# A change to a kernel

A Trainium2 kernel in raw Bass. Each change is traced through the code before it is run; then its result is given, and at the end why.

## The inputs

From the reference program:

~~~python
kernel_name = 'mk_vit_tower_d1_tok_img512_r4_a38f97'
~~~

The reference program's inputs, by name, type and shape:

~~~text
x: float32 [128, 64, 64, 3]
L0_tok_conv_w: float32 [16, 16, 15, 128]
L0_tok_conv_b: float32 [128]
L0_tok_gamma: float32 [128]
L0_tok_beta: float32 [128]
L0_tok_dense_w: float32 [128, 128]
L0_tok_dense_b: float32 [128]
L0_attn_wq: float32 [128, 128]
L0_attn_bq: float32 [128]
L0_attn_wk: float32 [128, 128]
L0_attn_bk: float32 [128]
L0_attn_wv: float32 [128, 128]
L0_attn_bv: float32 [128]
L0_attn_wg: float32 [128, 128]
L0_attn_bg: float32 [128]
L0_ffn_gate_w: float32 [64, 128]
L0_ffn_w1: float32 [64, 128, 64]
L0_ffn_w3: float32 [64, 128, 64]
L0_ffn_w2: float32 [64, 64, 128]
L0_ffn_sw1: float32 [128, 128]
L0_ffn_sw3: float32 [128, 128]
L0_ffn_sw2: float32 [128, 128]
~~~

## The kernel

This version passes the check below. Parts that the changes do not touch are left out, as marked.

~~~python
from contextlib import ExitStack
import numpy as np
import concourse.bass as bass
from concourse import mybir
F32 = mybir.dt.float32
BF16 = mybir.dt.bfloat16
I32 = mybir.dt.int32
U32 = mybir.dt.uint32
ALU = mybir.AluOpType
ACT = mybir.ActivationFunctionType
AX = mybir.AxisListType
P = 128
IMAGES, SIDE, CH = 128, 64, 3
PATCH = 16
GRID = SIDE // PATCH
T = GRID * GRID
TOKENS = IMAGES * T
NT = TOKENS // P
TG = 4
NG = NT // TG
GN = TG * P
TS = 2
NS = NT // TS
LATE = 5
GB = IMAGES // NG
KP = PATCH * PATCH * CH
NCH = KP // P
EDGE = PATCH * CH
HEADS = 8
HD = P // HEADS
QM = 4
NE = 64
TOPK = 2
CAP = 256
HID = 64
BLK = 128
EG = 4
NEG = NE // EG
NOV = 32
BIG = 1 << 20
LN_TOK, LN = 1e-3, 1e-5
ROUTE_SCALE = 2.5
ROWS = NE * CAP + NOV * BLK
assert (TOKENS * TOPK) // (BLK + 1) < NOV
def constants():
    ident = np.eye(P, dtype=np.float32)
    center = ident - np.float32(1.0 / P)
    gam = (1.0 - 2.0 ** (-5.0 - np.arange(HEADS, dtype=np.float32))).astype(np.float32)
    j, i = np.arange(P)[:, None], np.arange(P)[None, :]
    keep = (j // T == i // T) & (j >= i)
    decay = np.zeros((P, HEADS, P), np.float32)
# ... lines 52 to 54 left out
    before = (j < i).astype(np.float32)
# ... lines 56 to 60 left out
NC_CONST = 3 * P + 2 * NE + QM + HEADS * P
def tower(nc, xp, xe, wp, we, sq, w13, w2, vecs, rows, cst, out):
    ctx = ExitStack()
    with ctx:
        def sb(name, shape, dt=F32):
            return ctx.enter_context(nc.sbuf_tensor(name, shape, dt))
        def sem(name):
            return ctx.enter_context(nc.semaphore(name))
        buf = nc.dram_tensor("expert_rows", (ROWS, P), F32, kind="Internal").ap()
        C = sb("C", [P, NC_CONST])
# ... lines 71 to 75 left out
        head = C[:, 3 * P + 2 * NE:3 * P + 2 * NE + QM]
        decay = C[:, 3 * P + 2 * NE + QM:NC_CONST]
        V = sb("V", [P, 5])
        conv_b, gamma, beta, bq, bk = (V[:, n:n + 1] for n in range(5))
        R = sb("R", [P, 3 * P])
        vg_bias, dense_bias = R[:, 0:2 * P], R[:, 2 * P:3 * P]
        SQ = sb("SQ", [P, 8 * P + NE])
        dw, wq, wk, wvg, s1, s3, s2, gw = (SQ[:, a:b] for a, b in (
            (0, P), (P, 2 * P), (2 * P, 3 * P), (3 * P, 5 * P), (5 * P, 6 * P), (6 * P, 7 * P),
            (7 * P, 8 * P), (8 * P, 8 * P + NE)))
        WP = sb("WP", [P, 2, 5, NCH // 2, P])
        W = sb("W", [P, NCH, P])
        WE = sb("WE", [2 * EDGE, 2, P])
        gdw = sb("gdw", [P, P])
        WD = sb("WD", [P, P])
        betab = sb("betab", [P, P])
        cvec = sb("cvec", [P, P])
        bqm = sb("bqm", [P, QM])
        before = sb("before", [P, P], BF16)
        ones = sb("ones", [P, P], BF16)
        mhalf = sb("mhalf", [P, 1])
        FILLR = 16
        fill = sb("fill", [P, FILLR, P])
        XR = 8
        X = sb("X", [P, 2, NCH, GN])
        XE = sb("XE", [2 * EDGE, 2, 2, GN])
# ... lines 102 to 110 left out
        qm = sb("qm", [P, 2, QM, P])
        kT = sb("kT", [P, 2, 2, P])
        vg = sb("vg", [P, 4, 2 * P])
        ST = sb("ST", [P, 2, HEADS, P])
# ... lines 115 to 122 left out
        OH = sb("OH", [P, 4, TOPK, NE], BF16)
# ... lines 124 to 131 left out
        NW = 6
        NY = 4
# ... lines 134 to 138 left out
        hT = sb("hT", [P, 2, EG, BLK])
        ys = sb("ys", [P, NY, EG, P])
        shg = sb("shg", [P, TS * P])
        shT = sb("shT", [P, TS, P])
        ovv = sb("ovv", [P, NE])
        ovw = sb("ovw", [P, NE])
        ovl = sb("ovl", [P, NOV])
        ovf = sb("ovf", [P, NOV])
        ovrow = sb("ovrow", [P, NOV], I32)
        ovexp = sb("ovexp", [P, NOV], I32)
        ovm = sb("ovm", [P, NOV])
        ova = sb("ova", [P, NOV])
        ovc = sb("ovc", [P, 8])
        ovs = sb("ovs", [P, 1])
        ovn = sb("ovn", [P, 1], I32)
        pr = X[:, :, :, :].rearrange("p a c n -> p (a c n)")[:, 0:NT * TOPK * P].rearrange(
            "p (t k d) -> p t k d", t=NT, k=TOPK)
        bank = [ctx.enter_context(nc.psum_tensor(f"bank{n}", [P, 512], F32)) for n in range(8)]
        CONV, A, TR, QK, VG, S0, S1, O = bank
        XT = A, S1
        GU = bank[2:4]
        Y = bank[4:6]
        SH1, SH3 = CONV[:, 0:TS * P], CONV[:, TS * P:2 * TS * P]
        c_in, v_in, r_in, sq_in, we_in = sem("c_in"), sem("v_in"), sem("r_in"), sem("sq_in"), sem("we_in")
        wp_in = [sem("wp_in0"), sem("wp_in1")]
        x_in = [[sem(f"x_in{n}_{part}") for part in range(3)] for n in range(2)]
        filled_tile, filled, pr_zeroed = sem("filled_tile"), sem("filled"), sem("pr_zeroed")
        spare_filled = sem("spare_filled")
        ones_set, kT_zeroed = sem("ones_set"), sem("kT_zeroed")
        w_ready, wd_in_ready, wd_ps, wd_ready, cvec_ready, bqm_ready, before_ready = (sem(n) for n in (
            "w_ready", "wd_in_ready", "wd_ps", "wd_ready", "cvec_ready", "bqm_ready", "before_ready"))
        conv_ps, yT_ready = sem("conv_ps"), sem("yT_ready")
        y_ps, ystat, r1_ready, h_ready, hstat, r2_ready = (sem(n) for n in (
            "y_ps", "ystat", "r1_ready", "h_ready", "hstat", "r2_ready"))
        xn_ready, xnT_ps, xnT_ready = sem("xn_ready"), sem("xnT_ps"), sem("xnT_ready")
        qk_ps, vg_ps, qk_ready, vg_ready, g_ready = (sem(n) for n in (
            "qk_ps", "vg_ps", "qk_ready", "vg_ready", "g_ready"))
        s_ps, st_ready, av_ps, av_read, h2stat, r3_ready, h2_ready = (sem(n) for n in (
            "s_ps", "st_ready", "av_ps", "av_read", "h2stat", "r3_ready", "h2_ready"))
        xf_ready, x2T_ps, x2T_ready, lg_ps, th_ready, oh_ready = (sem(n) for n in (
            "xf_ready", "x2T_ps", "x2T_ready", "lg_ps", "th_ready", "oh_ready"))
        acc_ready, pos_ps, pos_read, slot_ready = (sem(n) for n in (
            "acc_ready", "pos_ps", "pos_read", "slot_ready"))
        sent = [sem(f"sent{n}") for n in range(XR)]
        dve_step, pool_step = sem("dve_step"), sem("pool_step")
        count_ps, list_ready = sem("count_ps"), sem("list_ready")
        xb_in = [sem(f"xb_in{n}") for n in range(NW + 1)]
        ew_in = [sem(f"ew_in{n}") for n in range(NW + 1)]
        xbT_ps, xbT_ready, gu_ps, gs_ready, hT_ready, ey_ps, ys_ready = (sem(n) for n in (
            "xbT_ps", "xbT_ready", "gu_ps", "gs_ready", "hT_ready", "ey_ps", "ys_ready"))
        put = [sem(f"put{n}") for n in range(NY)]
        sh_ps, shg_ready, shT_ready, so_ps, so_ready = (sem(n) for n in (
            "sh_ps", "shg_ready", "shT_ready", "so_ps", "so_ready"))
        pr_in = [sem(f"pr_in{n}") for n in range(NS)]
        fin_ready, stored = sem("fin_ready"), sem("stored")
        block = ctx.enter_context(nc.Block())
        NB = NEG + 1
        OVER = NEG - NY
        def group(i):
            return i if i < OVER else i - 1
        def loaded(i):
            return (NW, EG) if i == OVER else (group(i) % NW, group(i) // NW + 1)
        def run_before(g):
            return g + 1 if g < OVER else g + 2
        def stores(i):
            return sum(EG if j == OVER else 1 for j in range(i % NY, min(i, NB), NY))
        MORE = NOV // EG - 1
        LAST = NT + 5
        SHARED = [TG * (NG - 1) - 1 + p for p in range(LATE)]
        assert all(i >= TS * p + TS + 3 for p, i in enumerate(SHARED)) and SHARED[-1] + 1 < LAST
        FILLS = NE * CAP // P // FILLR
        SPARES = NOV * BLK // P // FILLR
        assert FILLS * FILLR * P == NE * CAP and SPARES * FILLR * P == NOV * BLK
        def first_blocks(g):
            return buf[g * EG * CAP:(g + 1) * EG * CAP].rearrange("(e s) w -> s e w", e=EG)[0:BLK]
        @block.sync
        def _(sp):
            HC = NCH // 2
            def load_group(g):
                if g >= 2:
                    sp.wait_ge(conv_ps, g - 1)
                for n in range(2):
                    if g == 0:
                        sp.dma_start(WP[:, n], wp[n]).then_inc(wp_in[n], 16)
                    sp.dma_start(X[:, g % 2, n * HC:(n + 1) * HC], xp[g, :, n * HC:(n + 1) * HC]
                                 ).then_inc(x_in[g % 2][n], 16)
                sp.dma_start(XE[:, g % 2], xe[g]).then_inc(x_in[g % 2][2], 16)
            load_group(0)
            sp.dma_start(WE[:, :, :], we.rearrange("(c k) d -> k c d", k=2 * EDGE)).then_inc(we_in, 16)
            sp.dma_start(V[:, :], vecs).then_inc(v_in, 16)
            sp.dma_start(SQ[:, :], sq).then_inc(sq_in, 16)
            sp.dma_start(C[:, :], cst).then_inc(c_in, 16)
            sp.dma_start(R[:, :], rows.partition_broadcast(P)).then_inc(r_in, 16)
            load_group(1)
            sp.wait_ge(filled_tile, 1)
            main = buf[0:NE * CAP].rearrange("(p r) w -> p r w", p=P)
            spare = buf[NE * CAP:].rearrange("(p r) w -> p r w", p=P)
            for n in range(FILLS):
                if n == 3:
                    load_group(2)
                sp.dma_start(main[:, n * FILLR:(n + 1) * FILLR], fill[:, :, :]).then_inc(filled, 16)
            load_group(3)
            for n in range(SPARES):
                sp.dma_start(spare[:, n * FILLR:(n + 1) * FILLR], fill[:, :, :]).then_inc(spare_filled, 16)
            def load_weights(g):
                if g >= NW:
                    sp.wait_ge(ey_ps, run_before(g - NW))
                sp.dma_start(w13s[:, g % NW], w13[g * EG:(g + 1) * EG].rearrange("e d n -> d e n")
                             ).then_inc(ew_in[g % NW], 16)
                sp.dma_start(w2s[HID:P, g % NW], w2[g * EG:(g + 1) * EG].rearrange("e d n -> d e n")
                             ).then_inc(ew_in[g % NW], 16)
            def load_rows(g):
                if g >= NW:
                    sp.wait_ge(xbT_ps, run_before(g - NW))
                sp.dma_start(xb[:, g % NW], first_blocks(g)).then_inc(xb_in[g % NW], 16)
            def load_overflow(n, e):
                row = sp.value_load(ovrow[0:1, bass.ds(n * EG + e, 1)], min_val=0,
                                    max_val=NE * CAP + (NOV - 1) * BLK)
                sp.dma_start(xb[:, NW, e], buf[bass.ds(row, BLK), :]).then_inc(xb_in[NW], 16)
                exp = sp.value_load(ovexp[0:1, bass.ds(n * EG + e, 1)], min_val=0, max_val=NE - 1)
                sp.dma_start(w13s[:, NW, e],
                             w13[bass.ds(exp, 1)].rearrange("e d n -> (e d) n")).then_inc(ew_in[NW], 16)
                sp.dma_start(w2s[HID:P, NW, e],
                             w2[bass.ds(exp, 1)].rearrange("e d n -> (e d) n")).then_inc(ew_in[NW], 16)
            for q in range(NW):
                load_weights(q)
            for n in range(XR):
                sp.wait_ge(sent[n], 16 * TOPK * (NT // XR))
            for q in range(NW):
                load_rows(q)
            sp.wait_ge(list_ready, 1)
            sp.wait_ge(spare_filled, 16 * SPARES)
            for g in range(NW, NEG):
                if (g - NW) % 2 == 0 and (g - NW) // 2 < EG:
                    load_overflow(0, (g - NW) // 2)
                load_weights(g)
                load_rows(g)
            more = sp.value_load(ovn[0:1, 0:1], min_val=0, max_val=NOV // EG - 1)
            for n in range(MORE):
                with sp.If(more > n):
                    sp.wait_ge(ey_ps, NB + n)
                    for e in range(EG):
                        load_overflow(n + 1, e)
            ov = out.rearrange("(t p) d -> p t d", p=P)
            for p in range(NS):
                sp.wait_ge(fin_ready, p + 1)
                sp.dma_start(ov[:, p * TS:(p + 1) * TS], h[:, p * TS:(p + 1) * TS]).then_inc(stored, 16)
            sp.wait_ge(stored, 16 * NS)
        @block.tensor
        def _(pe):
            HC = NCH // 2
            def conv(g, j):
                if j % HC == 0:
                    pe.wait_ge(x_in[g % 2][j // HC], 16 * (g // 2 + 1))
                    if g == 0 and j < NCH:
                        pe.wait_ge(w_ready, j // HC + 1)
                    if g == 0 and j == NCH:
                        pe.wait_ge(we_in, 16)
                if j == 0 and g >= 1:
                    pe.wait_ge(yT_ready, g)
                if j < NCH:
                    w, x = W[:, j], X[:, g % 2, j]
                else:
                    w, x = WE[:, j - NCH], XE[:, g % 2, j - NCH]
                mm = nc.tensor.matmul(CONV[:, :], w, x, start=(j == 0), stop=(j == NCH + 1))
                if j == NCH + 1:
                    mm.then_inc(conv_ps, 1)
            def embed(t):
                pe.wait_ge(yT_ready, t // TG + 1)
                if t >= 1:
                    pe.wait_ge(h_ready, t)
                y = yT[:, t // TG % 2, t % TG * P:(t % TG + 1) * P]
                nc.tensor.transpose(A[:, 0:P], y, ident)
                nc.tensor.matmul(A[:, P:2 * P], y, WD[:, :], start=True, stop=True).then_inc(y_ps, 1)
            def turn_xn(t):
                pe.wait_ge(xn_ready, t + 1)
                if t >= 4:
                    pe.wait_ge(x2T_ready, t - 3)
                nc.tensor.transpose(TR[:, 0:P], xn[:, t % 2], ident).then_inc(xnT_ps, 1)
            def project(t):
                pe.wait_ge(xnT_ready, t + 1)
                if t >= 1:
                    pe.wait_ge(qk_ready, t)
                nc.tensor.matmul(QK[:, 0:P], wq, xnT[:, t % 2], start=True, stop=True)
                nc.tensor.matmul(QK[:, P:2 * P], wk, xnT[:, t % 2], start=True, stop=True).then_inc(qk_ps, 1)
                if t >= 1:
                    pe.wait_ge(vg_ready, t)
                nc.tensor.matmul(VG[:, 0:2 * P], xnT[:, t % 2], wvg, start=True, stop=True).then_inc(vg_ps, 1)
            def scores(t):
                pe.wait_ge(qk_ready, t + 1)
                if t >= 1:
                    pe.wait_ge(st_ready, 2 * t)
                for n, s in enumerate((S0, S1)):
                    mm = nc.tensor.matmul(s[:, :], kT[:, t % 2, n], qm[:, t % 2].rearrange("p a i -> p (a i)"),
                                          start=True, stop=True)
                mm.then_inc(s_ps, 1)
            def attend(t, n):
                if n == 0:
                    pe.wait_ge(vg_ready, t + 1)
                    if t >= 2:
                        pe.wait_ge(th_ready, t - 1)
                pe.wait_ge(st_ready, 2 * t + n + 1)
                for hh in range(n * QM, (n + 1) * QM):
                    mm = nc.tensor.matmul(O[:, hh * HD:(hh + 1) * HD], ST[:, t % 2, hh],
                                          vg[:, t % 4, hh * HD:(hh + 1) * HD], start=True, stop=True)
                if n == 1:
                    mm.then_inc(av_ps, 1)
            def places(t):
                pe.wait_ge(oh_ready, t + 1)
# ... lines 348 to 350 left out
                if t >= 1:
                    pe.wait_ge(acc_ready, t)
                pe.wait_ge(av_read, min(t + 3, NT))
                pe.wait_ge(th_ready, t + 1)
                for k in range(TOPK):
                    mm = nc.tensor.matmul(O[:, 0:NE], before[:, :], OH[:, t % 4, k],
                                          start=(k == 0), stop=(t == 0 and k == TOPK - 1))
                if t >= 1:
                    mm = nc.tensor.matmul(O[:, 0:NE], ones[:, :], acc[:, t % 3], start=False, stop=True)
                mm.then_inc(pos_ps, 1)
            def turn_xf(t):
                pe.wait_ge(xf_ready, t + 1)
                pe.wait_ge(xnT_ready, min(t + 4, NT))
                nc.tensor.transpose(TR[:, 0:P], xrow[:, t % XR], ident).then_inc(x2T_ps, 1)
            def logits(t):
                pe.wait_ge(x2T_ready, t + 1)
                if t >= 1:
                    pe.wait_ge(pos_read, t)
                pe.wait_ge(av_read, min(t + 2, NT))
                nc.tensor.matmul(O[:, 0:NE], x2T[:, t], gw, start=True, stop=True).then_inc(lg_ps, 1)
            def shared_up(p):
                pe.wait_ge(x2T_ready, TS * (p + 1))
                if p == 0:
                    pe.wait_ge(yT_ready, NG)
                else:
                    pe.wait_ge(so_ready, p)
                x = x2T[:, p * TS:(p + 1) * TS].rearrange("p t n -> p (t n)")
                nc.tensor.matmul(SH1, s1, x, start=True, stop=True)
                nc.tensor.matmul(SH3, s3, x, start=True, stop=True).then_inc(sh_ps, 1)
            def shared_down(p):
                pe.wait_ge(shT_ready, p + 1)
                for n in range(TS):
                    mm = nc.tensor.matmul(SH1[:, n * P:(n + 1) * P], shT[:, n], s2, start=True, stop=True)
                mm.then_inc(so_ps, 1)
            for j in range(NCH + 2):
                conv(0, j)
            pe.wait_ge(c_in, 16)
            pe.wait_ge(sq_in, 16)
            pe.wait_ge(wd_in_ready, 1)
            nc.tensor.matmul(QK[:, 0:P], center, gdw[:, :], start=True, stop=True)
            nc.tensor.matmul(VG[:, 0:P], betab[:, :], dw, start=True, stop=True).then_inc(wd_ps, 1)
            pe.wait_ge(wd_ready, 1)
            pe.wait_ge(cvec_ready, 1)
            def conv_step(i, n):
                g, j = (i + 1) // TG + 1, 2 * ((i + 1) % TG) + n
                if i == 0:
                    conv(g, n)
                if g < NG:
                    conv(g, j)
            embed(0)
            for i in range(LAST):
                if 0 <= i - 2 < NT:
                    scores(i - 2)
                if 0 <= i - 4 < NT:
                    turn_xf(i - 4)
                if 0 <= i - 3 < NT:
                    attend(i - 3, 0)
                if i - 1 in SHARED:
                    shared_down(SHARED.index(i - 1))
                if 0 <= i - 1 < NT:
                    project(i - 1)
                if 0 <= i - 3 < NT:
                    attend(i - 3, 1)
                conv_step(i, 0)
                if i in SHARED:
                    shared_up(SHARED.index(i))
# ... lines 417 to 426 left out
            pe.wait_ge(pos_read, NT)
            nc.tensor.matmul(O[:, 0:NE], ones[:, :], acc[:, NT % 3], start=True, stop=True).then_inc(count_ps, 1)
            def turn_rows(q, u, v=0, first=False, back=2):
                if not first:
                    pe.wait_ge(xbT_ready, q - back + 1)
                for e in range(EG):
                    mm = nc.tensor.transpose(XT[u][:, e * BLK:(e + 1) * BLK], xb[:, v, e], ident)
                mm.then_inc(xbT_ps, 1)
            def gate_up(q, u, v=0, first=False, back=2):
                if not first:
                    pe.wait_ge(hT_ready, q - back + 1)
                pe.wait_ge(xbT_ready, q + 1)
                for e in range(EG):
                    mm = nc.tensor.matmul(GU[u][:, e * BLK:(e + 1) * BLK], w13s[:, v, e], xbT[:, u, e],
                                          start=True, stop=True)
                mm.then_inc(gu_ps, 1)
            def down(q, u, v=0, first=False, back=2):
                if not first:
                    pe.wait_ge(ys_ready, q - back + 1)
                pe.wait_ge(hT_ready, q + 1)
                for e in range(EG):
                    mm = nc.tensor.matmul(Y[u][:, e * P:(e + 1) * P], hT[HID:P, u, e], w2s[HID:P, v, e],
                                          start=True, stop=True)
                mm.then_inc(ey_ps, 1)
            for i in range(NB + 2):
                if i < NB:
# ... lines 453 to 474 left out
        def _(act):
            def evac_y(g):
                act.wait_ge(conv_ps, g + 1)
                if g == 0:
                    act.wait_ge(v_in, 16)
                if g >= 2:
                    act.wait_ge(y_ps, TG * (g - 1))
                nc.scalar.activation(yT[:, g % 2].rearrange("d (b p) -> d b p", p=T),
                                     CONV[:, :].rearrange("d (p b) -> d b p", p=T),
                                     ACT.Identity, bias=conv_b).then_inc(yT_ready, 1)
            def evac_xn(t):
                act.wait_ge(xnT_ps, t + 1)
                if t >= 2:
                    act.wait_ge(vg_ps, t - 1)
                nc.scalar.activation(xnT[:, t % 2], TR[:, 0:P], ACT.Copy).then_inc(xnT_ready, 1)
            def evac_qk(t):
# ... lines 491 to 494 left out
                if t >= 2:
                    act.wait_ge(s_ps, t - 1)
                for m in range(QM):
                    nc.scalar.activation(qm[:, t % 2, m], QK[:, 0:P], ACT.Identity,
                                         bias=bqm[:, m:m + 1], scale=head[:, m:m + 1])
                for n in range(2):
                    own = slice(n * P // 2, (n + 1) * P // 2)
                    ins = nc.scalar.activation(kT[own, t % 2, n], QK[own, P:2 * P], ACT.Identity, bias=bk[own])
                ins.then_inc(qk_ready, 1)
            def gates(t):
                act.wait_ge(vg_ready, t + 1)
                nc.scalar.activation(vg[:, t % 4, P:2 * P], vg[:, t % 4, P:2 * P], ACT.Silu).then_inc(g_ready, 1)
            def evac_xf(t):
                act.wait_ge(x2T_ps, t + 1)
                nc.scalar.activation(x2T[:, t], TR[:, 0:P], ACT.Copy).then_inc(x2T_ready, 1)
            def tanhs(t):
                act.wait_ge(lg_ps, t + 1)
                if t >= 2:
                    act.wait_ge(oh_ready, t - 1)
                nc.scalar.activation(th[:, t % 2], O[:, 0:NE], ACT.Tanh, scale=0.5).then_inc(th_ready, 1)
            def shared_gate(p):
                act.wait_ge(sh_ps, p + 1)
                if p >= 1:
                    act.wait_ge(shT_ready, p)
                nc.scalar.activation(shg[:, :], SH1, ACT.Silu).then_inc(shg_ready, 1)
# ... lines 520 to 536 left out
            def evac_rows(q, u, v=0, first=False, back=2):
                act.wait_ge(xbT_ps, q + 1)
                if not first:
                    act.wait_ge(gu_ps, q - back + 1)
                nc.scalar.activation(xbT[:, u].rearrange("p e s -> p (e s)"), XT[u][:, :], ACT.Copy
                                     ).then_inc(xbT_ready, 1)
            def gate(q, u, v=0, first=False, back=2):
                act.wait_ge(gu_ps, q + 1)
                if not first:
                    act.wait_ge(hT_ready, q - back + 1)
                nc.scalar.activation(gs[HID:P, u], GU[u][0:HID, :], ACT.Silu).then_inc(gs_ready, 1)
            for i in range(NB + 1):
                if i < NB:
                    evac_rows(i, i % 2, first=i < 2)
                if 0 <= i - 1 < NB:
                    gate(i - 1, (i - 1) % 2, first=i - 1 < 2)
            for p in range(LATE, NS):
                shared_gate(p)
            more = act.value_load(ovn[0:1, 0:1], min_val=0, max_val=NOV // EG - 1)
            for n in range(MORE):
                with act.If(more > n):
                    evac_rows(n + NB, 0, back=1)
                    gate(n + NB, 0, back=1)
        @block.vector
        def _(dve):
            steps = [0]
            def own(ins):
                steps[0] += 1
                ins.then_inc(dve_step, 1)
                dve.wait_ge(dve_step, steps[0])
            HC = NCH // 2
            for n in range(2):
                dve.wait_ge(wp_in[n], 16)
                c = slice(n * HC, (n + 1) * HC)
                own(nc.vector.tensor_tensor(W[:, c], WP[:, n, 0], WP[:, n, 1], ALU.add))
                for s in range(2, 5):
                    ins = nc.vector.tensor_tensor(W[:, c], W[:, c], WP[:, n, s], ALU.add)
                    if s == 4:
                        ins.then_inc(w_ready, 1)
                    else:
                        own(ins)
            dve.wait_ge(v_in, 16)
            dve.wait_ge(sq_in, 16)
            nc.vector.tensor_scalar(gdw[:, :], dw, gamma, None, ALU.mult)
            nc.vector.tensor_copy(betab[:, :], beta.to_broadcast([P, P])).then_inc(wd_in_ready, 1)
            dve.wait_ge(c_in, 16)
            nc.vector.tensor_copy(before[:, :], before_f).then_inc(before_ready, 1)
            nc.vector.tensor_scalar(bqm[:, :], head, bq, None, ALU.mult).then_inc(bqm_ready, 1)
            dve.wait_ge(r_in, 16)
            dve.wait_ge(wd_ps, 1)
            nc.vector.tensor_tensor(cvec[:, :], VG[:, 0:P], dense_bias, ALU.add).then_inc(cvec_ready, 1)
            def step(ins):
                steps[0] += 1
                ins.then_inc(dve_step, 1)
                return steps[0]
# ... lines 592 to 636 left out
            def middle_steps(i):
                a, f = 0 <= i - 3 < NT, 0 <= i - 5 < NT
                t, u = i - 3, i - 5
                if a:
                    dve.wait_ge(av_ps, t + 1)
                    dve.wait_ge(g_ready, t + 1)
                    nc.vector.tensor_tensor(go[:, :], O[:, 0:P], vg[:, t % 4, P:2 * P], ALU.mult
                                            ).then_inc(av_read, 1)
                if a:
                    dve.wait_ge(av_read, t + 1)
                    nc.vector.tensor_tensor(h[:, t], h[:, t], go[:, :], ALU.add).then_inc(h2_ready, 1)
                if f:
# ... lines 649 to 670 left out
            def bias_vg(t):
                dve.wait_ge(vg_ps, t + 1)
                if t >= 4:
                    dve.wait_ge(av_ps, t - 3)
                nc.vector.tensor_tensor(vg[:, t % 4], VG[:, 0:2 * P], vg_bias, ALU.add).then_inc(vg_ready, 1)
            def norm_h(t):
                dve.wait_ge(r2_ready, t + 1)
                if t >= 2:
                    dve.wait_ge(xnT_ps, t - 1)
                nc.vector.tensor_scalar(xn[:, t % 2], h[:, t], mv2[:, t % 2, 0:1], rs2[:, t % 2],
                                        ALU.subtract, ALU.mult).then_inc(xn_ready, 1)
            def norm_h2(t):
                dve.wait_ge(r3_ready, t + 1)
                if t >= XR:
                    dve.wait_ge(sent[t % XR], 16 * TOPK * (t // XR))
                    dve.wait_ge(x2T_ps, t - XR + 1)
                nc.vector.tensor_scalar(xrow[:, t % XR], h[:, t], mv3[:, t % 2, 0:1], rs3[:, t % 2],
                                        ALU.subtract, ALU.mult).then_inc(xf_ready, 1)
            def decay_scores(t):
                dve.wait_ge(s_ps, t + 1)
                if t >= 2:
                    dve.wait_ge(av_ps, t - 1)
                for n, s in enumerate((S0, S1)):
                    nc.vector.tensor_tensor(
                        ST[:, t % 2, n * QM:(n + 1) * QM].rearrange("p a i -> p (a i)"), s[:, :],
                        decay[:, n * 512:(n + 1) * 512], ALU.mult).then_inc(st_ready, 1)
            def shared_hidden(p):
                dve.wait_ge(shg_ready, p + 1)
                if p >= 1:
                    dve.wait_ge(so_ps, p)
                nc.vector.tensor_tensor(shT[:, :].rearrange("p t n -> p (t n)"), SH3, shg[:, :],
                                        ALU.mult).then_inc(shT_ready, 1)
            def shared_add(p):
                dve.wait_ge(so_ps, p + 1)
                hp = h[:, p * TS:(p + 1) * TS].rearrange("p t n -> p (t n)")
                nc.vector.tensor_tensor(hp, SH1, hp, ALU.add).then_inc(so_ready, 1)
# ... lines 707 to 730 left out
            nc.vector.tensor_scalar(ovm[:, :], ovl[:, :], 0.5, None, ALU.is_gt)
            own(nc.vector.tensor_scalar(ova[:, :], expert[:, 0:NOV], -1.0, -float(BLK), ALU.add, ALU.mult))
            own(nc.vector.tensor_tensor(ovm[:, :], ovm[:, :], ova[:, :], ALU.mult))
            own(nc.vector.scalar_tensor_tensor(out=ovm[:, :], in0=expert[:, 0:NOV], scalar=float(BLK),
                                               in1=ovm[:, :], op0=ALU.mult, op1=ALU.add))
            nc.vector.scalar_tensor_tensor(out=ovrow[:, :], in0=ovf[:, :], scalar=float(CAP),
                                           in1=ovm[:, :], op0=ALU.mult, op1=ALU.add)
            nc.vector.tensor_scalar(ovexp[:, :], ovf[:, :], float(NE - 1), None, ALU.min)
            own(nc.vector.tensor_scalar(ovc[:, :], ovl[:, ::EG], 0.5, None, ALU.is_gt))
            own(nc.vector.tensor_reduce(ovs[:, :], ovc[:, 1:], AX.X, ALU.add))
            nc.vector.tensor_copy(ovn[:, :], ovs[:, :]).then_inc(list_ready, 1)
            def hidden(q, u, v=0, first=False, back=2):
                dve.wait_ge(gs_ready, q + 1)
                if not first:
                    dve.wait_ge(ey_ps, q - back + 1)
                nc.vector.tensor_tensor(hT[HID:P, u].rearrange("p e s -> p (e s)"), GU[u][HID:P, :],
                                        gs[HID:P, u], ALU.mult).then_inc(hT_ready, 1)
            def evac_out(q, u):
                dve.wait_ge(ey_ps, q + 1)
                z = q % NY if q < NB else 0
                if q >= NB:
                    dve.wait_ge(put[0], 16 * (stores(NY * NB) + (q - NB) * EG))
                elif q >= NY:
                    dve.wait_ge(put[z], 16 * stores(q))
                nc.vector.tensor_copy(ys[:, z].rearrange("p e n -> p (e n)"), Y[u][:, :]).then_inc(ys_ready, 1)
            for i in range(NB + 2):
                if 0 <= i - 1 < NB:
                    hidden(i - 1, (i - 1) % 2, first=i - 1 < 2)
                if 0 <= i - 2 < NB:
                    evac_out(i - 2, (i - 2) % 2)
            for p in range(LATE, NS):
                shared_hidden(p)
                shared_add(p)
            more = dve.value_load(ovn[0:1, 0:1], min_val=0, max_val=NOV // EG - 1)
            for n in range(MORE):
                with dve.If(more > n):
                    hidden(n + NB, 0, back=1)
                    evac_out(n + NB, 0)
            for p in range(NS):
                dve.wait_ge(pr_in[p], 16 * TOPK * TS)
# ... lines 771 to 781 left out
        def _(pool):
            steps = [0]
            def own(ins):
                steps[0] += 1
                ins.then_inc(pool_step, 1)
                pool.wait_ge(pool_step, steps[0])
            pool.memset(kT[:, :, :, :], 0.0).then_inc(kT_zeroed, 1)
            pool.memset(fill[:, :, :], 0.0).then_inc(filled_tile, 1)
            pool.memset(mhalf[:, :], -0.5)
# ... lines 791 to 793 left out
            def rstd(t, stat, eps, mv, ve, rs, ready):
                pool.wait_ge(stat, t + 1)
                own(pool.tensor_scalar(ve[:, t % 2], mv[:, t % 2, 1:2], 1.0, eps, ALU.mult, ALU.add))
                pool.tensor_tensor(rs[:, t % 2], ve[:, t % 2], mhalf[:, :], ALU.pow).then_inc(ready, 1)
            def accumulate(t):
                pool.wait_ge(oh_ready, t + 1)
                if t >= 2:
                    pool.wait_ge(pos_ps, t - 1)
                own(pool.tensor_tensor(acc[:, (t + 1) % 3], acc[:, t % 3], OH[:, t % 4, 0], ALU.add))
                pool.tensor_tensor(acc[:, (t + 1) % 3], acc[:, (t + 1) % 3], OH[:, t % 4, 1], ALU.add
                                   ).then_inc(acc_ready, 1)
                pool.wait_ge(acc_ready, t + 1)
            def send(t, k):
                pool.wait_ge(slot_ready, t + 1)
                pool.wait_ge(xf_ready, t + 1)
                if t == 0:
                    pool.wait_ge(filled, 16 * FILLS)
                pool.indirect_dma_start(
                    buf, bass.IndirectOffsetOnAxis(ap=slots[:, k, t:t + 1], axis=0),
                    xrow[:, t % XR], None, bounds_check=NE * CAP - 1, oob_is_err=False
                ).then_inc(sent[t % XR], 16)
            for i in range(LAST):
# ... lines 816 to 822 left out
                    rstd(i, hstat, LN, mv2, ve2, rs2, r2_ready)
                if 0 <= i - 6 < NT:
                    send(i - 6, 1)
                if 0 <= i - 3 < NT:
                    rstd(i - 3, h2stat, LN, mv3, ve3, rs3, r3_ready)
            for k in range(TOPK):
                send(NT - 1, k)
            pool.wait_ge(conv_ps, NG)
            pool.memset(pr[:, :, :, :], 0.0).then_inc(pr_zeroed, 1)
            def store_rows(q, z):
                pool.wait_ge(ys_ready, q + 1)
                if q < NB and q != OVER:
                    pool.dma_start(first_blocks(group(q)), ys[:, z]).then_inc(put[z], 16)
                else:
                    n = 0 if q == OVER else q - NB + 1
                    for e in range(EG):
                        row = pool.value_load(ovrow[0:1, bass.ds(n * EG + e, 1)], min_val=0,
                                              max_val=NE * CAP + (NOV - 1) * BLK)
                        pool.dma_start(buf[bass.ds(row, BLK), :], ys[:, z, e]).then_inc(put[z], 16)
            for q in range(NB):
                store_rows(q, q % NY)
            more = pool.value_load(ovn[0:1, 0:1], min_val=0, max_val=NOV // EG - 1)
            for n in range(MORE):
                with pool.If(more > n):
                    store_rows(n + NB, 0)
                    pool.wait_ge(put[0], 16 * (stores(NY * NB) + (n + 1) * EG))
            for z in range(NY):
                pool.wait_ge(put[z], 16 * stores(NY * NB + z))
            pool.wait_ge(pr_zeroed, 1)
            for t in range(NT):
                for k in range(TOPK):
                    pool.indirect_dma_start(
                        pr[:, t, k], None, buf,
                        bass.IndirectOffsetOnAxis(ap=slots[:, k, t:t + 1], axis=0),
                        bounds_check=NE * CAP - 1, oob_is_err=False).then_inc(pr_in[t // TS], 16)
def kernel(x, L0_tok_conv_w, L0_tok_conv_b, L0_tok_gamma, L0_tok_beta, L0_tok_dense_w, L0_tok_dense_b,
           L0_attn_wq, L0_attn_bq, L0_attn_wk, L0_attn_bk, L0_attn_wv, L0_attn_bv, L0_attn_wg, L0_attn_bg,
# ... lines 860 to 862 left out
    x = np.asarray(x)
    img = x.reshape(NG, GB, GRID, PATCH, GRID, PATCH, CH).transpose(0, 3, 5, 6, 2, 4, 1)
    xp = np.ascontiguousarray(img).reshape(NG, NCH, P, GN).transpose(0, 2, 1, 3)
    xe = np.zeros((NG, 4, EDGE, GRID, GRID, GB), x.dtype)
    xe[:, 0, :, 1:] = img[:, PATCH - 1].reshape(NG, EDGE, GRID, GRID, GB)[:, :, :-1]
    xe[:, 1, :, :-1] = img[:, 0].reshape(NG, EDGE, GRID, GRID, GB)[:, :, 1:]
    xe[:, 2, :, :, 1:] = img[:, :, PATCH - 1].reshape(NG, EDGE, GRID, GRID, GB)[:, :, :, :-1]
    xe[:, 3, :, :, :-1] = img[:, :, 0].reshape(NG, EDGE, GRID, GRID, GB)[:, :, :, 1:]
    xe = xe.reshape(NG, 2, 2 * EDGE, GN).transpose(0, 2, 1, 3)
    cw = np.asarray(L0_tok_conv_w).reshape(PATCH, PATCH, 5, CH, P)
    wp = np.zeros((5, PATCH, PATCH, CH, P), cw.dtype)
    wp[0] = cw[:, :, 0]
    wp[1, :, :-1] = cw[:, 1:, 1]
    wp[2, :, 1:] = cw[:, :-1, 2]
    wp[3, :-1] = cw[1:, :, 3]
    wp[4, 1:] = cw[:-1, :, 4]
    wp = wp.reshape(5, 2, NCH // 2, P, P).transpose(1, 3, 0, 2, 4)
    we = np.concatenate([cw[0, :, 3].reshape(EDGE, P), cw[PATCH - 1, :, 4].reshape(EDGE, P),
                         cw[:, 0, 1].reshape(EDGE, P), cw[:, PATCH - 1, 2].reshape(EDGE, P)])
    sq = np.concatenate([np.asarray(L0_tok_dense_w), np.asarray(L0_attn_wq).T, np.asarray(L0_attn_wk).T,
                         np.asarray(L0_attn_wv).T, np.asarray(L0_attn_wg).T, np.asarray(L0_ffn_sw1),
                         np.asarray(L0_ffn_sw3), np.asarray(L0_ffn_sw2), np.asarray(L0_ffn_gate_w).T], 1)
    w13 = np.concatenate([np.asarray(L0_ffn_w1), np.asarray(L0_ffn_w3)], 2)
    vecs = np.stack([np.asarray(v) for v in (L0_tok_conv_b, L0_tok_gamma, L0_tok_beta, L0_attn_bq, L0_attn_bk)], 1)
    rows = np.concatenate([np.asarray(L0_attn_bv), np.asarray(L0_attn_bg), np.asarray(L0_tok_dense_b)])
    cst = constants()
    nc = bacc.Bacc("TRN2", target_bir_lowering=False, num_devices=1)
    arrays, args = {}, []
    for name, a in (("xp", xp), ("xe", xe), ("wp", wp), ("we", we), ("sq", sq), ("w13", w13),
                    ("w2", np.asarray(L0_ffn_w2)), ("vecs", vecs), ("rows", rows), ("cst", cst)):
        a = np.ascontiguousarray(a)
        arrays[name] = a
        args.append(nc.dram_tensor(name, a.shape, mybir.dt.from_np(a.dtype), kind="ExternalInput").ap())
    res = nc.dram_tensor("out", (TOKENS, P), F32, kind="ExternalOutput").ap()
    tower(nc, *args, res)
    r = run_bass_kernel_spmd(nc, [arrays], core_ids=[0])
    return np.asarray(r.results[0]["out"]).reshape(IMAGES, T, P)
~~~

## The check

Each version is built for the chip and then run in the instruction-level simulator with its race detector on. The run must end, and the outputs must be finite and agree with the reference within bounds. A version can fail by a data race, a semaphore race, a deadlock, NaN or inf, wrong values, a read of memory that it has not written, or a refusal by the build. The simulator fills memory that was never written with NaN and refuses most reads of bytes that still belong to an earlier tile.

## Change 1, to the kernel above

~~~diff
--- before.py
+++ after.py
@@ -21,10 +21,12 @@
 GN = TG * P
 TS = 2
 NS = NT // TS
-LATE = 5
+LATE = 6
 GB = IMAGES // NG
 KP = PATCH * PATCH * CH
 NCH = KP // P
+NL = 3
+HC = NCH // NL
 EDGE = PATCH * CH
 HEADS = 8
 HD = P // HEADS
@@ -83,7 +85,7 @@
         dw, wq, wk, wvg, s1, s3, s2, gw = (SQ[:, a:b] for a, b in (
             (0, P), (P, 2 * P), (2 * P, 3 * P), (3 * P, 5 * P), (5 * P, 6 * P), (6 * P, 7 * P),
             (7 * P, 8 * P), (8 * P, 8 * P + NE)))
-        WP = sb("WP", [P, 2, 5, NCH // 2, P])
+        WP = sb("WP", [P, NL, 5, HC, P])
         W = sb("W", [P, NCH, P])
         WE = sb("WE", [2 * EDGE, 2, P])
         gdw = sb("gdw", [P, P])
@@ -159,9 +161,10 @@
         GU = bank[2:4]
         Y = bank[4:6]
         SH1, SH3 = CONV[:, 0:TS * P], CONV[:, TS * P:2 * TS * P]
-        c_in, v_in, r_in, sq_in, we_in = sem("c_in"), sem("v_in"), sem("r_in"), sem("sq_in"), sem("we_in")
-        wp_in = [sem("wp_in0"), sem("wp_in1")]
-        x_in = [[sem(f"x_in{n}_{part}") for part in range(3)] for n in range(2)]
+        c_in, decay_in, v_in, r_in, sq_in, we_in = (sem(n) for n in (
+            "c_in", "decay_in", "v_in", "r_in", "sq_in", "we_in"))
+        wp_in = [sem(f"wp_in{n}") for n in range(NL)]
+        x_in = [[sem(f"x_in{n}_{part}") for part in range(NL + 1)] for n in range(2)]
         filled_tile, filled, pr_zeroed = sem("filled_tile"), sem("filled"), sem("pr_zeroed")
         spare_filled = sem("spare_filled")
         ones_set, kT_zeroed = sem("ones_set"), sem("kT_zeroed")
@@ -186,7 +189,7 @@
         ew_in = [sem(f"ew_in{n}") for n in range(NW + 1)]
         xbT_ps, xbT_ready, gu_ps, gs_ready, hT_ready, ey_ps, ys_ready = (sem(n) for n in (
             "xbT_ps", "xbT_ready", "gu_ps", "gs_ready", "hT_ready", "ey_ps", "ys_ready"))
-        put = [sem(f"put{n}") for n in range(NY)]
+        put, put_over = [sem(f"put{n}") for n in range(NY)], sem("put_over")
         sh_ps, shg_ready, shT_ready, so_ps, so_ready = (sem(n) for n in (
             "sh_ps", "shg_ready", "shT_ready", "so_ps", "so_ready"))
         pr_in = [sem(f"pr_in{n}") for n in range(NS)]
@@ -201,7 +204,7 @@
         def run_before(g):
             return g + 1 if g < OVER else g + 2
         def stores(i):
-            return sum(EG if j == OVER else 1 for j in range(i % NY, min(i, NB), NY))
+            return sum(j != OVER for j in range(i % NY, min(i, NB), NY))
         MORE = NOV // EG - 1
         LAST = NT + 5
         SHARED = [TG * (NG - 1) - 1 + p for p in range(LATE)]
@@ -213,23 +216,23 @@
             return buf[g * EG * CAP:(g + 1) * EG * CAP].rearrange("(e s) w -> s e w", e=EG)[0:BLK]
         @block.sync
         def _(sp):
-            HC = NCH // 2
             def load_group(g):
                 if g >= 2:
                     sp.wait_ge(conv_ps, g - 1)
-                for n in range(2):
+                for n in range(NL):
                     if g == 0:
                         sp.dma_start(WP[:, n], wp[n]).then_inc(wp_in[n], 16)
                     sp.dma_start(X[:, g % 2, n * HC:(n + 1) * HC], xp[g, :, n * HC:(n + 1) * HC]
                                  ).then_inc(x_in[g % 2][n], 16)
-                sp.dma_start(XE[:, g % 2], xe[g]).then_inc(x_in[g % 2][2], 16)
+                sp.dma_start(XE[:, g % 2], xe[g]).then_inc(x_in[g % 2][NL], 16)
             load_group(0)
             sp.dma_start(WE[:, :, :], we.rearrange("(c k) d -> k c d", k=2 * EDGE)).then_inc(we_in, 16)
             sp.dma_start(V[:, :], vecs).then_inc(v_in, 16)
             sp.dma_start(SQ[:, :], sq).then_inc(sq_in, 16)
-            sp.dma_start(C[:, :], cst).then_inc(c_in, 16)
+            sp.dma_start(C[:, 0:NC_CONST - HEADS * P], cst[:, 0:NC_CONST - HEADS * P]).then_inc(c_in, 16)
             sp.dma_start(R[:, :], rows.partition_broadcast(P)).then_inc(r_in, 16)
             load_group(1)
+            sp.dma_start(decay, cst[:, NC_CONST - HEADS * P:]).then_inc(decay_in, 16)
             sp.wait_ge(filled_tile, 1)
             main = buf[0:NE * CAP].rearrange("(p r) w -> p r w", p=P)
             spare = buf[NE * CAP:].rearrange("(p r) w -> p r w", p=P)
@@ -260,6 +263,13 @@
                              w13[bass.ds(exp, 1)].rearrange("e d n -> (e d) n")).then_inc(ew_in[NW], 16)
                 sp.dma_start(w2s[HID:P, NW, e],
                              w2[bass.ds(exp, 1)].rearrange("e d n -> (e d) n")).then_inc(ew_in[NW], 16)
+            def store_overflow(n, q):
+                z = q % NY if q < NB else 0
+                sp.wait_ge(ys_ready, q + 1)
+                for e in range(EG):
+                    row = sp.value_load(ovrow[0:1, bass.ds(n * EG + e, 1)], min_val=0,
+                                        max_val=NE * CAP + (NOV - 1) * BLK)
+                    sp.dma_start(buf[bass.ds(row, BLK), :], ys[:, z, e]).then_inc(put_over, 16)
             for q in range(NW):
                 load_weights(q)
             for n in range(XR):
@@ -273,12 +283,14 @@
                     load_overflow(0, (g - NW) // 2)
                 load_weights(g)
                 load_rows(g)
+            store_overflow(0, OVER)
             more = sp.value_load(ovn[0:1, 0:1], min_val=0, max_val=NOV // EG - 1)
             for n in range(MORE):
                 with sp.If(more > n):
                     sp.wait_ge(ey_ps, NB + n)
                     for e in range(EG):
                         load_overflow(n + 1, e)
+                    store_overflow(n + 1, NB + n)
             ov = out.rearrange("(t p) d -> p t d", p=P)
             for p in range(NS):
                 sp.wait_ge(fin_ready, p + 1)
@@ -286,7 +298,6 @@
             sp.wait_ge(stored, 16 * NS)
         @block.tensor
         def _(pe):
-            HC = NCH // 2
             def conv(g, j):
                 if j % HC == 0:
                     pe.wait_ge(x_in[g % 2][j // HC], 16 * (g // 2 + 1))
@@ -324,17 +335,20 @@
                 if t >= 1:
                     pe.wait_ge(vg_ready, t)
                 nc.tensor.matmul(VG[:, 0:2 * P], xnT[:, t % 2], wvg, start=True, stop=True).then_inc(vg_ps, 1)
-            def scores(t):
-                pe.wait_ge(qk_ready, t + 1)
-                if t >= 1:
-                    pe.wait_ge(st_ready, 2 * t)
-                for n, s in enumerate((S0, S1)):
-                    mm = nc.tensor.matmul(s[:, :], kT[:, t % 2, n], qm[:, t % 2].rearrange("p a i -> p (a i)"),
-                                          start=True, stop=True)
-                mm.then_inc(s_ps, 1)
+            def scores(t, n):
+                if n == 0:
+                    pe.wait_ge(qk_ready, t + 1)
+                    if t >= 1:
+                        pe.wait_ge(st_ready, 2 * t)
+                mm = nc.tensor.matmul((S0, S1)[n][:, :], kT[:, t % 2, n], qm[:, t % 2].rearrange("p a i -> p (a i)"),
+                                      start=True, stop=True)
+                if n == 1:
+                    mm.then_inc(s_ps, 1)
             def attend(t, n):
                 if n == 0:
                     pe.wait_ge(vg_ready, t + 1)
+                    if t >= 1:
+                        pe.wait_ge(av_read, t)
                     if t >= 2:
                         pe.wait_ge(th_ready, t - 1)
                 pe.wait_ge(st_ready, 2 * t + n + 1)
@@ -400,11 +414,13 @@
             embed(0)
             for i in range(LAST):
                 if 0 <= i - 2 < NT:
-                    scores(i - 2)
+                    scores(i - 2, 0)
+                if 0 <= i - 3 < NT:
+                    attend(i - 3, 0)
+                if 0 <= i - 2 < NT:
+                    scores(i - 2, 1)
                 if 0 <= i - 4 < NT:
                     turn_xf(i - 4)
-                if 0 <= i - 3 < NT:
-                    attend(i - 3, 0)
                 if i - 1 in SHARED:
                     shared_down(SHARED.index(i - 1))
                 if 0 <= i - 1 < NT:
@@ -564,8 +580,7 @@
                 steps[0] += 1
                 ins.then_inc(dve_step, 1)
                 dve.wait_ge(dve_step, steps[0])
-            HC = NCH // 2
-            for n in range(2):
+            for n in range(NL):
                 dve.wait_ge(wp_in[n], 16)
                 c = slice(n * HC, (n + 1) * HC)
                 own(nc.vector.tensor_tensor(W[:, c], WP[:, n, 0], WP[:, n, 1], ALU.add))
@@ -688,6 +703,8 @@
                                         ALU.subtract, ALU.mult).then_inc(xf_ready, 1)
             def decay_scores(t):
                 dve.wait_ge(s_ps, t + 1)
+                if t == 0:
+                    dve.wait_ge(decay_in, 16)
                 if t >= 2:
                     dve.wait_ge(av_ps, t - 1)
                 for n, s in enumerate((S0, S1)):
@@ -748,10 +765,10 @@
             def evac_out(q, u):
                 dve.wait_ge(ey_ps, q + 1)
                 z = q % NY if q < NB else 0
-                if q >= NB:
-                    dve.wait_ge(put[0], 16 * (stores(NY * NB) + (q - NB) * EG))
-                elif q >= NY:
-                    dve.wait_ge(put[z], 16 * stores(q))
+                if q >= NY:
+                    dve.wait_ge(put[z], 16 * (stores(q) if q < NB else stores(NY * NB)))
+                if q >= NB or q == OVER + NY:
+                    dve.wait_ge(put_over, 16 * EG * max(q - NB + 1, 1))
                 nc.vector.tensor_copy(ys[:, z].rearrange("p e n -> p (e n)"), Y[u][:, :]).then_inc(ys_ready, 1)
             for i in range(NB + 2):
                 if 0 <= i - 1 < NB:
@@ -829,23 +846,15 @@
                 send(NT - 1, k)
             pool.wait_ge(conv_ps, NG)
             pool.memset(pr[:, :, :, :], 0.0).then_inc(pr_zeroed, 1)
-            def store_rows(q, z):
-                pool.wait_ge(ys_ready, q + 1)
-                if q < NB and q != OVER:
-                    pool.dma_start(first_blocks(group(q)), ys[:, z]).then_inc(put[z], 16)
-                else:
-                    n = 0 if q == OVER else q - NB + 1
-                    for e in range(EG):
-                        row = pool.value_load(ovrow[0:1, bass.ds(n * EG + e, 1)], min_val=0,
-                                              max_val=NE * CAP + (NOV - 1) * BLK)
-                        pool.dma_start(buf[bass.ds(row, BLK), :], ys[:, z, e]).then_inc(put[z], 16)
             for q in range(NB):
-                store_rows(q, q % NY)
+                if q != OVER:
+                    pool.wait_ge(ys_ready, q + 1)
+                    pool.dma_start(first_blocks(group(q)), ys[:, q % NY]).then_inc(put[q % NY], 16)
             more = pool.value_load(ovn[0:1, 0:1], min_val=0, max_val=NOV // EG - 1)
             for n in range(MORE):
                 with pool.If(more > n):
-                    store_rows(n + NB, 0)
-                    pool.wait_ge(put[0], 16 * (stores(NY * NB) + (n + 1) * EG))
+                    pool.wait_ge(put_over, 16 * EG * (n + 2))
+            pool.wait_ge(put_over, 16 * EG)
             for z in range(NY):
                 pool.wait_ge(put[z], 16 * stores(NY * NB + z))
             pool.wait_ge(pr_zeroed, 1)
@@ -876,7 +885,7 @@
     wp[2, :, 1:] = cw[:, :-1, 2]
     wp[3, :-1] = cw[1:, :, 3]
     wp[4, 1:] = cw[:-1, :, 4]
-    wp = wp.reshape(5, 2, NCH // 2, P, P).transpose(1, 3, 0, 2, 4)
+    wp = wp.reshape(5, NL, HC, P, P).transpose(1, 3, 0, 2, 4)
     we = np.concatenate([cw[0, :, 3].reshape(EDGE, P), cw[PATCH - 1, :, 4].reshape(EDGE, P),
                          cw[:, 0, 1].reshape(EDGE, P), cw[:, PATCH - 1, 2].reshape(EDGE, P)])
     sq = np.concatenate([np.asarray(L0_tok_dense_w), np.asarray(L0_attn_wq).T, np.asarray(L0_attn_wk).T,
~~~

### Trace

1. Hunks in order.
- Constants: `LATE` 5→6, new `NL = 3`, global `HC = NCH // NL`.
- `WP` becomes `[P, NL, 5, HC, P]`.
- Semaphores: `decay_in`, a third `wp_in`, a fourth `x_in` part per slot, `put_over`.
- `stores` no longer counts run `OVER`.
- SP: three-part loads, `C` split in two DMAs, new `store_overflow`.
- PE: local `HC` gone, `scores` split in halves, `attend` gains an `av_read` wait, loop order changed.
- DVE: three weight chunks, `decay_in` wait, new waits in `evac_out`.
- Pool: overflow stores removed, `put_over` waits added.
- Host: `wp` reshaped.

2. Constants. TOKENS=2048, NT=16, NG=4, GN=512, KP=768, NCH=6, so HC=2. `WP` per partition is 3·5·2·128 words against 2·5·3·128: 15,360 bytes both ways. Five more semaphores bring the total to about 116 of the 256 on the core, of which some are reserved.

3. Does the host layout match? `wp.reshape(5, NL, HC, P, P).transpose(1, 3, 0, 2, 4)` gives [3, 128, 5, 2, 128], so `wp[n]` is [P,5,HC,P], the shape of `WP[:, n]`. Chunk n holds channels 2n and 2n+1, and DVE adds into `W[:, 2n:2n+2]`. The three chunks fill all six, each with one `w_ready` increment at `s == 4`.

4. Conv waits. For j=0,2,4,6, `j % HC == 0` picks `x_in` parts 0,1,2,3, and part 3 is the `XE` load (`x_in[g % 2][NL]`). For g=0 the `w_ready` thresholds are 1,2,3, and j=6 waits `we_in`. Step i=0 issues the odd order 0,2,1,3 for g=1: j=0 waits part 0, j=2 waits part 1, j=1 and j=3 are then covered. i=1 gives j=4,5; i=2 gives j=6,7. For g=2, `load_group(2)` waits `conv_ps` 1 and the conv waits 32. The four parts cover all eight operands.

5. `C` split. `NC_CONST - HEADS * P` is 3P+2NE+QM, exactly where `decay` starts. The first DMA writes everything below it under `c_in`; the second writes `decay` under `decay_in`. The printed reader is `decay_scores`, which waits `decay_in` at t=0, before its first `tensor_tensor`; later tiles follow on the same engine. `head`, `ident` and `center` stay in the `c_in` part.

6. Sixth early shared pair. `SHARED` is 11..16. The assert for p=5 needs 16 ≥ 15; the other needs 17 < 21. Are the operands ready? `shared_up(5)` waits `x2T_ready` 12; `turn_xf(i-4)` has reached tile 12 at i=16. `CONV` is free: group 3 ends at i=10 with j=7, and `yT_ready` NG is waited at p=0. `so_ready` 5 protects CONV for p=5. `shT` is protected by `so_ps`. `shared_add(5)` writes h tiles 10 and 11; the place of that call is left out, but the asserted margin leaves `turn_xf(11)` at i=15. The late loops on ACT and DVE start at `LATE`; the PE one is in lines left out.

7. `scores` split. `scores(t,0)` waits `qk_ready` and `st_ready` 2t, so both S banks have been read before either half is written. `s_ps` rises on the n=1 matmul; the Trainium skill's TensorE page says matmuls complete in program order, so it covers S0 too. `evac_qk` waits `s_ps` before reusing `qm` and `kT`, so both halves are protected.

8. Does `attend(t,0)`, now ahead of `turn_xf`, overwrite O while it is read? Formerly `turn_xf` in front waited `xf_ready` t, which carried the DVE read of the previous attend. The new `av_read` t replaces it: at i=4, attend(1) waits `av_read` 1. At i=10, attend(7) waits `av_read` 7 and `th_ready` 6, the tanh of tile 5. The waits in `logits` (`av_read` t+2) and `places` (t+3) fit tiles i-4 and i-5, so the last O user before attend(7) is logits(5) of iteration 9, and its tanh is waited. `pos_read` was waited by that logits. The reads of O are closed. `ST` and `vg` have their own waits.

9. Could the reorder deadlock? `scores(i-2,1)` and `turn_xf(i-4)` now sit behind `th_ready` i-4, `vg_ready` i-2 and `av_read` i-3. The products belong to earlier stages: go of tile i-4 (DVE middle of i-1), bias of tile i-3, tanh of tile i-5. A cycle could come, for one, from ACT placing `evac_xf(i-4)` ahead of `tanhs(i-5)`, or from DVE placing `decay_scores(i-2)` ahead of `bias_vg(i-3)` or of the go of tile i-4. The ACT and DVE loops are left out, so this is not decided; nothing printed makes a cycle.

10. Overflow stores. NEG=16, OVER=12, NB=17. SP runs `store_overflow(0, 12)`: z=0, waits `ys_ready` 13, then four DMAs raise `put_over` to 64. ys is written by DVE under that semaphore; `ovrow` was covered by `list_ready` on SP. SP DMAs are plain fp32 copies, legal on HWDGE. Pool skips q=12, so each block is stored once.

11. Reuse of `ys[:, 0]`. Run 16 is the next user of slot 0: `stores(16)` counts j=0,4,8 = 3, so it waits `put[0]` 48, and `q == OVER + NY` waits `put_over` 64. Run 17: `stores(68)` counts 0,4,8,16 = 4, wait 64 on `put[0]`, and `put_over` 64. Run 18 waits `put_over` 128, that is `store_overflow(1, 17)`. The last, run 23, waits 64·7=448. Other slots, such as q=13 (slot 1: j=1,5,9), wait 48 and Pool stored three. Counts agree.

12. Do increments of different batches mix on `put_over`? Batch 1 starts only after `ys_ready` 18, and evac_out(17) had waited `put_over` 64, so each threshold is a full batch sum. The warning about DMAs sharing a semaphore concerns partial counts; here every wait is for all four.

13. Cycle among SP, DVE and Pool? SP reaches the store after `load_weights(15)` and `load_rows(15)`, whose waits are `ey_ps` 10 and `xbT_ps` 10. Those runs need slots freed by Pool stores of earlier q. Run 12 needs no later load. Run 16 waits for SP, which waits only for run 12. In the If, SP waits `ey_ps` 17+n, loads, then waits `ys_ready` 18+n; PE, ACT and DVE run that round with loads already issued. No ring.

14. DRAM order. Pool's gather reads the rows of `buf` that `slots` names, up to row `NE * CAP - 1`. It waits every `put[z]` final count (64 for z=0), `put_over` 64 always and 64(n+2) inside each taken If. With more=0 that is 64, with more=7 it ends at 512. Overflow rows are distinct blocks: CAP·e+BLK or separate spare blocks, so loads of batch n+1 do not touch stores of batch n.

15. Weighing. No printed line leaves an access unordered. The riskiest new access is the SP read of `ys[:, 0]` for run 12 against DVE's write for run 16, closed by `dve.wait_ge(put_over, ...)` with 64. The remaining doubt is a stall through the unseen ACT and DVE loop order from the `attend` move. The forecast is that the version passes, with deadlock the next likeliest.

Verdict before the run: it passes the check (chance of passing: 84 in 100).

### Result

The version passed the check.

## Why change 1 passed

A near version failed with a data race:

~~~text
PsumBankConflict: PSUM bank conflict (core 0): PE WRITE(bank7) and the earlier DVE READ(bank7) both use PSUM bank 7, partitions 0-31, and nothing orders them: the earlier instruction is DVE instruction #49 and engine PE is only synchronized with DVE instructions through #47.
Prior Instruction I-3627 : DVE TensorTensor wait:S[g_ready]>=1 out=[dt.float32@go_set:[[128, 128], [1, 128]]] in=[dt.float32@bank7_set:[[512, 128], [1, 128]], dt.float32@vg_set+128:[[1024, 128], [1, 128]]] op=AluOpType.mult  update:S[av_read]++1
[cut]
~~~

From that version to this one:

~~~diff
--- before.py
+++ after.py
@@ -22,5 +22,5 @@
 TS = 2
 NS = NT // TS
-LATE = 1
+LATE = 6
 GB = IMAGES // NG
 KP = PATCH * PATCH * CH
@@ -348,4 +348,6 @@
                 if n == 0:
                     pe.wait_ge(vg_ready, t + 1)
+                    if t >= 1:
+                        pe.wait_ge(av_read, t)
                     if t >= 2:
                         pe.wait_ge(th_ready, t - 1)
~~~

Moving `attend(i - 3, 0)` ahead of `turn_xf(i - 4)` was the riskiest edit. The old order gave `attend(1, 0)` an indirect guard at i=4. `turn_xf(0)` waited `xf_ready` 1, which DVE raises in `norm_h2(0)`, after its read of O for tile 0. In the new order `attend(1, 0)` itself waits only `vg_ready` 2 and `st_ready` 3, `scores(2, 0)` before it waits `qk_ready` 3 and `st_ready` 4, and the `th_ready` wait starts at t=2. By the message, none of these waits reaches the DVE read of O for tile 0. The added `pe.wait_ge(av_read, t)` under `if t >= 1` restores the order.

The near version lacks exactly that wait. Its message names bank7 (O) and the DVE read `O[:, 0:P]` times `vg`, with `wait:S[g_ready]>=1` and `update:S[av_read]++1`, so tile 0. The PE write is not named; it is likely `attend(1, 0)`. PE knew DVE only through #47, and the read is #49. The other differing line, `LATE`, does not touch O.

For t >= 2, `th_ready` t-1 reaches back to `logits(t-2)`, which itself waited `av_read` t, so the new wait matters most at t=1. The rule is the checker's, from the message. The Trainium skill's PSUM page agrees: a TensorE write and a VectorE read of one bank and quadrant at once raise an error.

On a chip. No chip run of this version is shown, and a pass in the simulator leaves that open.

The trace in hindsight. The forecast was right. Step 8 decided it: it found the lost `xf_ready` cover and closed it with "At i=4, attend(1) waits `av_read` 1", the very wait the near version lacks. The recount confirms 116 semaphores, 15,360 bytes, `put[0]` 48 and 64, and `put_over` 64, 128, 448 and 512. Step 15 ranked the `ys[:, 0]` reuse as riskiest, though the near run broke at O. Step 8 rests partly on left-out lines for the iteration of `logits`, step 6 for the place of `shared_add`, and step 14 for the values of `ovf`. Step 9 left the ACT and DVE order open; the pass settles that doubt about a stall for the checked run.

To carry over. When matmuls into a shared PSUM bank are moved ahead of another instruction on the same engine, list the waits that instruction carried and check the first tiles, where guards such as `if t >= 2` are still off.
